# A change to a kernel

A Trainium2 kernel in Tile. Each change is traced through the code before it is run; then its result is given, and at the end why.

## The inputs

From the reference program:

~~~python
kernel_name = 'mk_seq_postln_d1_jaxref_r8_6560d0'
~~~

The reference program's inputs, by name, type and shape:

~~~text
L0_attn_x: float32 [8, 1024, 128]
L0_attn_in_proj_w: float32 [128, 772]
L0_attn_conv_w: float32 [4, 512]
L0_attn_conv_b: float32 [512]
L0_attn_norm_w: float32 [256]
L0_attn_out_proj_w: float32 [256, 128]
L0_attn_dt_bias: float32 [4]
L0_attn_A_log: float32 [4]
L0_attn_D: float32 [4]
L0_ffn_router_w: float32 [128, 14]
L0_ffn_rms_w: float32 [14, 128]
L0_ffn_w1: float32 [14, 128, 256]
L0_ffn_w2: float32 [14, 256, 128]
L0_ffn_rms_w_s: float32 [2, 128]
L0_ffn_w1_s: float32 [2, 128, 256]
L0_ffn_w2_s: float32 [2, 256, 128]
~~~

## The kernel

This version passes the check below. Parts that the changes do not touch are left out, as marked.

~~~python
from contextlib import ExitStack, nullcontext
import concourse.bass as bass
import concourse.tile as tile
from concourse import mybir
from concourse.masks import make_identity
from concourse._compat import with_exitstack
F32 = mybir.dt.float32
F16 = mybir.dt.float16
BF = mybir.dt.bfloat16
I32 = mybir.dt.int32
U32 = mybir.dt.uint32
AF = mybir.ActivationFunctionType
ALU = mybir.AluOpType
AX = mybir.AxisListType
PSUM = bass.MemoryType.PSUM
P = 128
NCK = 8
LB = P * NCK
NE = 14
XS = 256.0
HS = 4096.0
WS = 4096.0
class Stream:
    def __init__(self, gen, n, tc=None, boost=0):
        self.gen, self.n, self.done, self.alive = gen, float(n), 0, True
        self.tc, self.boost = tc, boost
        self.knot = (0, 0.0)
        self.off = 0.0
    def at(self):
        if self.off:
            return self.off + (1.0 - self.off) * self.done / self.n
        n0, f0 = self.knot
        if self.done < n0:
            return f0 * self.done / n0
        return f0 + (1.0 - f0) * (self.done - n0) / (self.n - n0)
    def step(self):
        try:
            with self.tc.high_priority(offset=self.boost) if self.boost else nullcontext():
                next(self.gen)
            self.done += 1
        except StopIteration:
            self.alive = False
def merge(streams):
    streams = [s for s in streams if s is not None]
    while True:
        live = [s for s in streams if s.alive]
        if not live:
            return
        min(live, key=lambda s: s.at()).step()
@with_exitstack
def mamba_moe_kernel(
# ... lines 52 to 70 left out
    segs=None,
    boosts=(100, 100),
    b3=100,
    fl=0.1,
# ... lines 75 to 79 left out
    offc=0.0,
    gd=True,
    m3=True,
    mt=True,
    L0=3,
    xl=2,
    es=0,
    sq=True,
    mk=False,
    sb=True,
    b9=1000,
    LL=3,
    NL=2,
    pre=(4, 6, 6),
    cs=3,
    ygb=5,
    rb=3,
# ... lines 97 to 104 left out
):
    nc = tc.nc
    NB = x.shape[0]
    if segs is None:
        segs = [2] * ((NB - 2) // 2) + [1] * (2 - NB % 2) if NB > 2 else [1] * NB
    seg_lo = [sum(segs[:i]) for i in range(len(segs))]
    seg_end = [lo + n - 1 for lo, n in zip(seg_lo, segs)]
    seg_of = [i for i, n in enumerate(segs) for _ in range(n)]
    xf = x.rearrange("b l d -> (b l) d")
    of = out.rearrange("b l d -> (b l) d")
    def pool(name, bufs, **kw):
        return ctx.enter_context(tc.tile_pool(name=name, bufs=bufs, **kw))
    cp = pool("const", 1)
    sp = pool("work", 2)
    pp = pool("ps", 1, space=PSUM)
    def psk(name):
        return pp.tile([P, 512], F32, tag="k", name=name, bufs=4)
    def psu(name):
        return pp.tile([P, 512], F32, tag="u", name=name, bufs=1)
    def pst(name):
        return pp.tile([P, 512], F32, tag="t", name=name, bufs=1)
    def mm(o, l, r, start=True, stop=True):
        return nc.tensor.matmul(o, lhsT=l, rhs=r, start=start, stop=stop)
    class Order:
# ... lines 129 to 131 left out
    def table(kind, bi):
        ins = bi.ins
        if Order.cur != kind:
            Order.prev, Order.group, Order.cur = Order.group, [], kind
        info = mybir.DependencyInfo(mybir.DependencyClass.NoSync, mybir.DependencyReason.DATA)
        deps = Order.prev if not Order.group else Order.group[:1]
        for d in deps:
            tc.add_manual_dep(ins, d.name, info, reason="activation table order")
        Order.group.append(ins)
        return bi
    def silu(o, i, scale=1.0):
        return table("S", nc.scalar.activation(o, i, AF.Silu, scale=scale))
    def exp(o, i, scale=1.0):
        return table("E", nc.scalar.activation(o, i, AF.Exp, scale=scale))
    marks = {}
    def behind(key):
        return tc.issue_after(marks[key]) if key in marks else nullcontext()
    B = [dict() for _ in range(NB)]
    def load_x(b):
        xT = B[b]["xT"] = sp.tile([P, 2, 2, 4, P], F16, tag="xT", name=f"xT{b}", bufs=3)
        for h in range(2):
            first = b == 0 and h == 1
            xt = sp.tile([P, 512], F32, tag="cq" if first else "xt", name=f"xt{b}_{h}", bufs=3 if first else 1)
# ... lines 155 to 157 left out
            x16 = sp.tile([P, 2, 512], F16, tag="yt" if first else "x16", name=f"x16_{b}_{h}", bufs=2 if first else 1)
            if b < xl:
                nc.scalar.activation(x16[:, 0, :], xt, AF.Copy, scale=XS)
                nc.vector.scalar_tensor_tensor(x16[:, 1, :], xt, XS, x16[:, 0, :], ALU.mult, ALU.subtract)
            else:
                nc.scalar.activation(xt, xt, AF.Copy, scale=XS)
                nc.scalar.copy(x16[:, 0, :], xt)
                nc.gpsimd.tensor_tensor(x16[:, 1, :], xt, x16[:, 0, :], ALU.subtract)
            marks["x"] = nc.sync.dma_start_transpose(xT[:, h].rearrange("p s c d -> p (s c) d"), x16.rearrange("p s n -> p (s n)")).ins
            yield
    wi_raw = sp.tile([P, 772], F32, tag="act", name="wi_raw", bufs=3)
    first_x = load_x(0)
    next(first_x)
    nc.sync.dma_start(wi_raw, in_w)
    next(first_x)
    ident = cp.tile([P, P], F32, name="ident")
    make_identity(nc, ident)
    cmask = sp.tile([P, P], F32, tag="cq", name="cmask", bufs=3)
    nc.gpsimd.memset(cmask, 1.0)
    nc.gpsimd.affine_select(out=cmask, in_=cmask, compare_op=ALU.is_ge, fill=0.0, base=0, pattern=[[1, P]], channel_multiplier=-1)
    tri_i = cp.tile([P, P], BF, name="tri_i")
    nc.vector.tensor_copy(tri_i, cmask)
    tri_s = cp.tile([P, P], BF, name="tri_s")
    nc.vector.tensor_tensor(tri_s, cmask, ident, ALU.subtract)
    ident_b = cp.tile([P, P], BF, name="ident_b")
    nc.vector.tensor_copy(ident_b, ident)
    negm = cp.tile([P, P], BF, name="negm")
    nc.gpsimd.memset(negm, 0.0)
    nc.gpsimd.affine_select(out=negm, in_=negm, compare_op=ALU.is_ge, fill=-30000.0, base=0, pattern=[[1, P]], channel_multiplier=-1)
    one_c = cp.tile([P, 1], F32, name="one_c")
    nc.vector.memset(one_c, 1.0)
    ones = cp.tile([P, P], BF, name="ones")
    nc.vector.memset(ones, 1.0)
    NR = 36
    sel = cp.tile([NR, 3, 4], BF, name="sel")
    nc.gpsimd.memset(sel, 0.0)
    for s in range(3):
        nc.gpsimd.affine_select(
            out=sel, in_=sel, compare_op=ALU.not_equal, fill=1.0, base=-4 * s, pattern=[[-12, 3], [-1, 4]], channel_multiplier=1
        )
    sel_e = cp.tile([NR, 2, P], BF, name="sel_e")
    nc.vector.tensor_copy(
        sel_e.rearrange("p q (a k) -> p (q a) k", a=2), sel[:, 2, :, None].to_broadcast([NR, 4, 64])
    )
    wi_s = sp.tile([P, 772], F32, tag="act", name="wi_s", bufs=3)
    nc.scalar.activation(wi_s, wi_raw, AF.Copy, scale=WS)
    wi = cp.tile([P, 2, 772], F16, name="wi")
    nc.vector.tensor_copy(wi[:, 0, :], wi_s)
    nc.vector.tensor_tensor(wi[:, 1, :], wi_s, wi[:, 0, :], ALU.subtract)
    dtb = cp.tile([P, 4], F32, name="dtb")
    nc.sync.dma_start(dtb, dt_bias.partition_broadcast(P))
    alog = cp.tile([P, 4], F32, name="alog")
    nc.sync.dma_start(alog, a_log.partition_broadcast(P))
    aneg = cp.tile([P, 4], F32, name="aneg")
    exp(aneg, alog)
    nc.vector.tensor_scalar_mul(aneg, aneg, -1.0)
    cw_raw = cp.tile([P, 4, 4], F32, name="cw_raw")
    for k in range(4):
        nc.sync.dma_start(cw_raw[:, k, :], conv_w[k].rearrange("(c p) -> p c", p=P))
    cw = cp.tile([P, 4, 4], F32, name="cw")
    nc.vector.tensor_scalar_mul(cw, cw_raw, 1.0 / (XS * WS))
    cb = cp.tile([P, 4], F32, name="cb")
    nc.sync.dma_start(cb, conv_b.rearrange("(c p) -> p c", p=P))
    drow = cp.tile([P, 4], F32, name="drow")
    nc.sync.dma_start(drow, d_skip.partition_broadcast(P))
    dvec = cp.tile([P, 2], F32, name="dvec")
    for k in range(2):
        nc.vector.tensor_copy(dvec[64 * k : 64 * k + 64, :], drow[64 * k : 64 * k + 64, k:4:2])
    nw = cp.tile([P, 2], F32, name="nw")
    nc.sync.dma_start(nw, norm_w.rearrange("(c p) -> p c", p=P))
    wo = cp.tile([P, 2, P], F32, name="wo")
# ... lines 229 to 231 left out
    wr_s = cp.tile([P, NE], F32, name="wr_s")
    nc.sync.dma_start(wr_s, router_w)
    nc.vector.tensor_scalar_mul(wr_s, wr_s, WS)
    wr = cp.tile([P, 2, NE], F16, name="wr")
    nc.vector.tensor_copy(wr[:, 0, :], wr_s)
    nc.vector.tensor_tensor(wr[:, 1, :], wr_s, wr[:, 0, :], ALU.subtract)
    rwr = cp.tile([P, NE + 2], F32, name="rwr")
    nc.sync.dma_start(rwr[:, 0:NE], rms_w.rearrange("e d -> d e"))
    nc.sync.dma_start(rwr[:, NE : NE + 2], rms_ws.rearrange("e d -> d e"))
    w1sh = cp.tile([P, 2, 2, 256], F16, name="w1sh")
    wdr = tc.dram_tile([NE * P, 512], F32, name="wdr")
    w2sh = cp.tile([P, 2, 2, P], F32, name="w2sh")
    nc.sync.dma_start(w2sh, w2s.rearrange("e (k p) d -> p e k d", p=P))
    rw4 = cp.tile([P, NE + 2], F32, name="rw4")
    nc.vector.tensor_scalar_mul(rw4, rwr, WS)
    def split_w1(src, ie, hi, lo):
        t = sp.tile([P, 256], F32, tag="yt", name=f"wp{ie}", bufs=2)
        nc.sync.dma_start(t, src)
        nc.scalar.activation(t, t, AF.Copy, scale=rw4[:, ie : ie + 1])
        nc.scalar.copy(hi, t)
        nc.gpsimd.tensor_tensor(lo, t, hi, ALU.subtract)
    def prep_stream():
        for e in range(2):
            split_w1(w1s[e], NE + e, w1sh[:, e, 0, :], w1sh[:, e, 1, :])
            yield
        for e in range(NE):
            w = sp.tile([P, 512], F32, tag="wt", name=f"we{e}", bufs=wb)
            wh = w[:, 0:256].bitcast(F16)
            split_w1(w1[e], e, wh[:, 0:256], wh[:, 256:512])
            nc.sync.dma_start(w[:, 256:512].rearrange("p (k d) -> p k d", d=P), w2[e].rearrange("(k p) d -> p k d", p=P))
            nc.sync.dma_start(wdr[e * P : (e + 1) * P, :], w)
            yield
    iota_i = cp.tile([P, NE], I32, name="iota_i")
    nc.gpsimd.iota(iota_i, pattern=[[1, NE]], base=0, channel_multiplier=0)
    iota_e = cp.tile([P, NE], F32, name="iota_e")
    nc.vector.tensor_copy(iota_e, iota_i)
    zrow = cp.tile([P, 256], F16, name="zrow")
    nc.gpsimd.memset(zrow, 0.0)
    slots = cp.tile([P, NB, 2, NCK], F32, name="slots")
    picks = cp.tile([P, NB, 2, NCK], F32, name="picks")
    gates = cp.tile([P, NB, 2, NCK], F32, name="gates")
    lall = cp.tile([P, 2, NCK, NE], F32, name="lall")
    mx8 = cp.tile([P, 2, NCK, 8], F32, name="mx8")
    magic = cp.tile([P, 16], I32, name="magic")
    nc.gpsimd.memset(magic, 0x5F3759DF)
    rtoks = [cp.tile([P, NCK, P], BF, name=f"rtok{i}") for i in range(1)]
    for r in rtoks:
        nc.gpsimd.memset(r, 0.0)
    xbufs, ybufs, cnts, ntls = [], [], [], []
    for i, n in enumerate(segs):
        nt = (2 * n * LB + NE * (P - 1)) // P
        xbufs.append(tc.dram_tile([nt * P, 256], F16, name=f"xbuf{i}"))
        ybufs.append(tc.dram_tile([nt * P, P], F32, name=f"ybuf{i}"))
        ntls.append(nt)
        ct = cp.tile([P, NE], F32, name=f"cnt{i}")
        nc.gpsimd.memset(ct, 0.0)
        cnts.append(ct)
    sidx = cp.tile([P, NB, 2, NCK], I32, name="sidx")
    resd = tc.dram_tile([NB * LB, P], F32, name="resd")
    def rsqrt(eng, y, a, n):
        t = sp.tile([P, 16], I32, tag="rsq_i", name="rsq_i", bufs=4)[:, 0:n]
        u = sp.tile([P, 16], F32, tag="rsq_u", name="rsq_u", bufs=4)[:, 0:n]
        nc.vector.tensor_scalar(t, a.bitcast(I32), 1, None, ALU.logical_shift_right)
        nc.vector.tensor_tensor(t, magic[:, 0:n], t, ALU.subtract)
        src = t.bitcast(F32)
        for k in range(3):
            eng.tensor_tensor(u, src, src, ALU.mult)
            eng.scalar_tensor_tensor(u, u, -0.5, a, ALU.mult, ALU.mult)
            eng.scalar_tensor_tensor(y, u, 1.5, src, ALU.add, ALU.mult)
            src = y
    tabs, scats = {}, {}
    def st1a(b):
        d = B[b]
        for _ in first_x if b == 0 else load_x(b):
            yield
        xT = d["xT"]
        if b in seg_lo:
            i = seg_lo.index(b)
            with behind("x"):
                nc.sync.dma_start(
                    xbufs[i].rearrange("(k p) d -> p k d", p=P), zrow[:, None, :].to_broadcast([P, ntls[i], 256])
                )
        yield
        pd = psk(f"pdt{b}")
        pdv = pd[:, 0:32].rearrange("p (c h) -> p c h", h=4)
        for c in range(NCK):
            for n, (i, j) in enumerate(((0, 0), (0, 1), (1, 0))):
                mm(pdv[:, c, :], xT[:, c // 4, i, c % 4, :], wi[:, j, 768:772], n == 0, n == 2)
        xd = sp.tile([P, NCK, 4], F32, tag="xd", name=f"xd{b}", bufs=2)
        nc.vector.scalar_tensor_tensor(xd, pdv, 1.0 / (XS * WS), dtb[:, None, :].to_broadcast([P, NCK, 4]), ALU.mult, ALU.add)
        d["xd"] = xd
        yield
    def soft(b):
        d = B[b]
        xd = d["xd"]
        shp = [P, NCK, 4]
        def t(n):
            return sp.tile(shp, F32, tag="sf_" + n, name=f"sf_{n}{b}", bufs=1)
        nab, u = t("nab"), t("u")
        nc.vector.scalar_tensor_tensor(nab, xd, -1.0, xd, ALU.mult, ALU.min)
        exp(u, nab)
        den, rec, s, s2, p = t("den"), t("rec"), t("s"), t("s2"), t("p")
        nc.vector.tensor_scalar_add(den, u, 2.0)
# ... lines 335 to 338 left out
        for k in (13, 11, 9, 7, 5, 3):
            nc.vector.scalar_tensor_tensor(p, p, 1.0 / k, s2, ALU.add, ALU.mult)
        nc.vector.scalar_tensor_tensor(p, p, 1.0, s, ALU.add, ALU.mult)
        mpos = t("mpos")
        nc.vector.tensor_scalar_max(mpos, xd, 0.0)
        dt = sp.tile(shp, F32, tag="dt", name=f"dt{b}", bufs=2)
        nc.vector.scalar_tensor_tensor(dt, p, 2.0, mpos, ALU.mult, ALU.add)
        d["dt"] = dt
        a, r = t("a"), t("r")
        nc.vector.tensor_tensor(a, dt, aneg[:, None, :].to_broadcast(shp), ALU.mult)
        nc.vector.tensor_scalar_max(a, a, -104.0)
        a3 = sp.tile([P, 3, 32], BF, tag="a3", name=f"a3_{b}", bufs=2)
        af, rf = a.rearrange("p c h -> p (c h)"), r.rearrange("p c h -> p (c h)")
        nc.vector.tensor_copy(a3[:, 0, :], af)
        nc.vector.tensor_tensor(rf, af, a3[:, 0, :], ALU.subtract)
        nc.vector.tensor_copy(a3[:, 1, :], rf)
        nc.vector.tensor_tensor(a3[:, 2, :], rf, a3[:, 1, :], ALU.subtract)
        pc = psu(f"pcum{b}")
        for k, w in ((0, tri_i), (1, ones)):
            for n in range(3):
                mm(pc[:, k * 32 : k * 32 + 32], w, a3[:, n, :], n == 0, n == 2)
        cum, tot = (pc[:, k * 32 : k * 32 + 32].rearrange("p (c h) -> p c h", h=4) for k in range(2))
        k3 = sp.tile([P, 3, NCK, 4], F32, tag="k3", name=f"k3_{b}", bufs=1)
        nc.vector.tensor_copy(k3[:, 0], cum)
        nc.vector.tensor_scalar_mul(k3[:, 1], cum, -1.0)
        exp(k3[:, 2], cum)
        wd = t("wd")
        nc.vector.tensor_tensor(wd, tot, k3[:, 0], ALU.subtract)
        ew = sp.tile(shp, F32, tag="ew", name=f"ew{b}", bufs=2)
        exp(ew, wd)
        d["ew"] = ew
        if b >= ex:
            nc.vector.tensor_tensor(ew, ew, dt, ALU.mult)
        et = sp.tile(shp, F32, tag="et", name=f"et{b}", bufs=2)
        exp(et, tot)
        d["et"] = et
        rt = rtoks[0]
        rv = rt[:, :, 0:NR].rearrange("p c (k s h) -> p s k c h", k=3, s=3)
        r3 = sp.tile([P, 3, NCK, 4], F32, tag="r3", name=f"r3_{b}", bufs=1)
        for k in range(3):
            nc.vector.tensor_copy(rv[:, 0, k], k3[:, k])
            nc.vector.tensor_tensor(r3[:, k], k3[:, k], rv[:, 0, k], ALU.subtract)
            nc.vector.tensor_copy(rv[:, 1, k], r3[:, k])
            marks["soft"] = nc.vector.tensor_tensor(rv[:, 2, k], r3[:, k], rv[:, 1, k], ALU.subtract).ins
        rT = sp.tile([P, NCK, P], BF, tag="rT", name=f"rT{b}", bufs=2)
        nc.sync.dma_start_transpose(rT, rt.rearrange("p c r -> p (c r)"))
        d["rT"] = rT
    def decay(b, c):
        d = B[b]
        rT = d["rT"]
        sg = psk(f"seg{b}_{c}")
        if not mk:
            mm(sg, ident_b, negm[:, None, :].to_broadcast([P, 4, P]), True, False)
        mm(sg, rT[0:NR, c, :], sel[:, 1, :, None].to_broadcast([NR, 4, P]), mk, False)
        for h in range(4):
            mm(sg[:, h * P : (h + 1) * P], sel[:, 0, h : h + 1].to_broadcast([NR, P]), rT[0:NR, c, :], False, h == 3)
        dm = sp.tile([P, 4, P], F32, tag="dm", name=f"dm{b}_{c}", bufs=8)
        exp(dm.rearrange("p h i -> p (h i)"), sg)
        d.setdefault("D", {})[c] = dm
    def gate_exp(b):
        t = sp.tile([P, NCK, NE], F32, tag="gl", name=f"gl{b}", bufs=1)
        nc.vector.tensor_tensor(t, lall[:, b % 2], mx8[:, b % 2, :, 0:1].to_broadcast([P, NCK, NE]), ALU.subtract)
        exp(t, t)
        z = sp.tile([P, NCK], F32, tag="gz", name=f"gz{b}", bufs=1)
        nc.vector.tensor_reduce(z, t, AX.X, ALU.add)
        e2 = sp.tile([P, NCK], F32, tag="ge", name=f"ge{b}", bufs=1)
        nc.vector.tensor_tensor(e2, mx8[:, b % 2, :, 1], mx8[:, b % 2, :, 0], ALU.subtract)
        exp(e2, e2)
        den = sp.tile([P, NCK], F32, tag="gd", name=f"gd{b}", bufs=1)
        nc.vector.scalar_tensor_tensor(den, z, 1e-9, e2, ALU.mult, ALU.add)
        nc.vector.tensor_scalar_add(den, den, 1.0)
        nc.vector.reciprocal(gates[:, b, 0, :], den)
        nc.vector.tensor_tensor(gates[:, b, 1, :], gates[:, b, 0, :], e2, ALU.mult)
    def proj(b, h, col, name):
        xT = B[b]["xT"]
        pb = psk(name)
        for n, (i, j) in enumerate(((0, 0), (0, 1), (1, 0))):
            mm(pb, wi[:, j, col : col + P], xT[:, h, i, :, :], n == 0, n == 2)
        return pb
    def st1b(b):
        d = B[b]
        xx = [sp.tile([P, LB], F32, tag="xx", name=f"xx{b}_{q}", bufs=5) for q in range(2)]
        bc = [sp.tile([P, LB], F32, tag="bc", name=f"bc{b}_{q}", bufs=4) for q in range(2)]
        d["x"], d["bc"] = xx, bc
        for q, cv in enumerate(xx + bc):
            if b == 0 and q == 3:
                raw = sp.tile([P, 2, LB], F32, tag="eb", name=f"raw{b}_{q}", bufs=1)[:, 0, :]
            else:
                raw = sp.tile([P, LB], F32, tag="act", name=f"raw{b}_{q}", bufs=3)
            for h in range(2):
                pb = proj(b, h, 256 + q * P, f"pj{b}_{q}_{h}")
                hs = slice(h * 512, (h + 1) * 512)
                nc.scalar.activation(cv[:, hs], pb, AF.Identity, bias=cb[:, q : q + 1], scale=cw[:, 0, q : q + 1])
                nc.scalar.copy(raw[:, hs], pb)
                yield
            for k in range(1, 4):
              with behind("soft") if b < cs else nullcontext():
                nc.vector.scalar_tensor_tensor(cv[:, k:], raw[:, : LB - k], cw[:, k, q : q + 1], cv[:, k:], ALU.mult, ALU.add)
                yield
            if b:
                silu(cv, cv)
            yield
        if b == 0:
            yield
            for cv in xx + bc:
                silu(cv, cv)
            yield
    def zgate(b, h):
        sz = sp.tile([P, 2, 512], F32, tag="sz", name=f"sz{b}_{h}", bufs=1)
        for q in range(2):
            silu(sz[:, q, :], proj(b, h, q * P, f"pz{b}_{h}_{q}"), scale=1.0 / (XS * WS))
        return sz
    def ssd(b):
        d = B[b]
        xx, bc, dt, ew, et, rT = d["x"], d["bc"], d["dt"], d["ew"], d["et"], d["rT"]
        eb = sp.tile([P, 2, LB], F32, tag="eb", name=f"eb{b}", bufs=1)
        for h in range(2):
            for q in range(2):
                pb = psk(f"peb{b}_{h}_{q}")
                mm(pb, sel_e[:, q], rT[0:NR, 4 * h : 4 * h + 4, :])
                nc.scalar.copy(eb[:, q, h * 512 : (h + 1) * 512], pb)
            yield
        S = None
        for c in range(NCK):
            if c % 4 == 1:
                sz = zgate(b, c // 4)
                yield
            cs = slice(c * P, (c + 1) * P)
            tr = pp.tile([P, 4, P], F32, tag="tr", name=f"tr{b}_{c}", bufs=1)
            for q in range(2):
                nc.tensor.transpose(tr[:, q, :], xx[q][:, cs], ident)
            nc.tensor.transpose(tr[:, 2, :], bc[0][:, cs], ident)
            mm(tr[:, 3, :], bc[0][:, cs], bc[1][:, cs])
            if mk:
                cbm = sp.tile([P, P], F32, tag="cbm", name=f"cbm{b}_{c}", bufs=1)
                nc.vector.tensor_tensor(cbm, tr[:, 3, :], tri_i, ALU.mult)
            xd = sp.tile([P, 256], F32, tag="xdt", name=f"xdt{b}_{c}", bufs=2)
            nc.vector.tensor_tensor(
                xd.rearrange("p (h k) -> p h k", h=4),
                tr[:, 0:2, :].rearrange("p q (a k) -> p (q a) k", a=2),
                dt[:, c, :, None].to_broadcast([P, 4, 64]),
                ALU.mult,
            )
            m = sp.tile([P, 4, P], F32, tag="mm", name=f"mm{b}_{c}", bufs=2)
            if mk:
                mi_ = nc.vector.scalar_tensor_tensor(
                    m, d["D"][c], 3e38, cbm[:, None, :].to_broadcast([P, 4, P]), ALU.min, ALU.mult
                )
            else:
                mi_ = nc.vector.tensor_tensor(m, d["D"][c], tr[:, 3:4, :].to_broadcast([P, 4, P]), ALU.mult)
            marks["dve"] = mi_.ins
            if c < NCK - 1:
                bt = sp.tile([P, P], F32, tag="bt", name=f"bt{b}_{c}", bufs=2)
                marks["act"] = nc.scalar.copy(bt, tr[:, 2, :]).ins
            yield
            py = pp.tile([P, 4, P], F32, tag="y", name=f"py{b}_{c}", bufs=1)
            for h in range(4):
                mm(py[(h % 2) * 64 : (h % 2) * 64 + 64, h // 2, :], xd[:, h * 64 : (h + 1) * 64], m[:, h, :])
            if c == 0:
                nc.vector.tensor_copy(eb[:, :, cs], py[:, 0:2, :])
            else:
                for q in range(2):
                    mm(py[:, 2 + q, :], S[:, q * P : (q + 1) * P], bc[1][:, cs])
                nc.vector.tensor_tensor(eb[:, :, cs], py[:, 2:4, :], eb[:, :, cs], ALU.mult)
                nc.vector.tensor_tensor(eb[:, :, cs], py[:, 0:2, :], eb[:, :, cs], ALU.add)
            yield
            if c < NCK - 1:
                xs = sp.tile([P, 256], F32, tag="xs", name=f"xs{b}_{c}", bufs=2)
                if b < ex:
                    marks["pool"] = nc.gpsimd.tensor_tensor(
                        xs.rearrange("p (h k) -> p h k", h=4),
                        xd.rearrange("p (h k) -> p h k", h=4),
                        ew[:, c, :, None].to_broadcast([P, 4, 64]),
                        ALU.mult,
                    ).ins
                else:
                    for h in range(4):
                        nc.scalar.activation(
                            xs[:, h * 64 : (h + 1) * 64],
                            tr[:, h // 2, (h % 2) * 64 : (h % 2) * 64 + 64],
                            AF.Copy,
                            scale=ew[:, c, h : h + 1],
                        )
                pu = psu(f"pu{b}_{c}")
                mm(pu[:, 0:256], bt, xs)
                Sn = sp.tile([P, 256], F32, tag="S", name=f"S{b}_{c}", bufs=2)
                if c == 0:
                    nc.scalar.copy(Sn, pu[:, 0:256])
                else:
                    sd = sp.tile([P, 256], F32, tag="sd", name=f"sd{b}_{c}", bufs=1)
                    (nc.gpsimd if b < es else nc.vector).tensor_tensor(
                        sd.rearrange("p (h k) -> p h k", h=4),
                        S.rearrange("p (h k) -> p h k", h=4),
                        et[:, c, :, None].to_broadcast([P, 4, 64]),
                        ALU.mult,
                    )
                    nc.vector.tensor_tensor(Sn, pu[:, 0:256], sd, ALU.add)
                S = Sn
            yield
            if c % 4 == 3:
                hs = slice((c - 3) * P, (c + 1) * P)
                for q in range(2):
                    nc.vector.scalar_tensor_tensor(xx[q][:, hs], xx[q][:, hs], dvec[:, q : q + 1], eb[:, q, hs], ALU.mult, ALU.add)
                    (nc.gpsimd if b < ey else nc.vector).tensor_tensor(xx[q][:, hs], xx[q][:, hs], sz[:, q, :], ALU.mult)
                yield
    def load_r(b):
        r = B[b]["r"] = sp.tile([P, NCK, P], F32, tag="r", name=f"r{b}", bufs=rb)
        with behind("x"):
            marks["sp"] = nc.sync.dma_start(r, xf[b * LB : (b + 1) * LB, :].rearrange("(c p) d -> p c d", p=P)).ins
    def st3(b):
        d = B[b]
# ... lines 550 to 552 left out
        st = sp.tile([P, NCK, 6], F32, tag="bn", name=f"bn{b}", bufs=2)
        mv = sp.tile([P, NCK, 2], F32, tag="mv", name=f"mv{b}", bufs=2)
        ssq = sp.tile([P, NCK], F32, tag="ssq", name=f"ssq{b}", bufs=2)
        if sq:
            pg = pst(f"pg{b}")
            for h in range(2):
                g2 = sp.tile([P, 2, 512], F32, tag="act", name=f"g2_{b}_{h}", bufs=3)
                for q in range(2):
                    nc.scalar.activation(g2[:, q, :], g[q][:, h * 512 : (h + 1) * 512], AF.Square)
                for c in range(4):
                    for q in range(2):
                        mm(pg[:, 4 * h + c : 4 * h + c + 1], g2[:, q, c * P : (c + 1) * P], one_c, q == 0, q == 1)
                yield
            src = pg[:, 0:NCK]
        else:
            for c in range(0, NCK, 2):
                pg = pst(f"pg{b}_{c}")
                for k in range(4):
                    nc.tensor.transpose(pg[:, k * P : (k + 1) * P], g[k % 2][:, (c + k // 2) * P : (c + k // 2 + 1) * P], ident)
                for k in range(2):
                    pk = pg[:, k * 256 : (k + 1) * 256]
                    nc.scalar.activation(pk, pk, AF.Square, accum_out=ssq[:, c + k : c + k + 1])
                yield
            src = ssq
        rs = sp.tile([P, NCK], F32, tag="rs", name=f"rs{b}", bufs=2)
        nc.vector.tensor_scalar(ssq, src, 1.0 / 256, 1e-5, ALU.mult, ALU.add)
        rsqrt(nc.vector, rs, ssq, NCK)
        yield
        for h in range(2):
            po = pst(f"po{b}_{h}")
            for k in range(4):
                c = 4 * h + k
                cs = slice(c * P, (c + 1) * P)
                for q in range(2):
                    mm(po[:, k * P : (k + 1) * P], g[q][:, cs], wo[:, q, :], q == 0, q == 1)
# ... lines 588 to 593 left out
        av = sp.tile([P, 2, NCK], F32, tag="av", name=f"av{b}", bufs=2)
# ... lines 595 to 597 left out
        ri = sp.tile([P, 2, NCK], F32, tag="ri", name=f"ri{b}", bufs=2)
        rsqrt(nc.vector, ri.rearrange("p a c -> p (a c)"), av.rearrange("p a c -> p (a c)"), 2 * NCK)
        sc = sp.tile([P, 3, NCK], F32, tag="sc", name=f"sc{b}", bufs=3)
# ... lines 601 to 605 left out
        hn16 = sp.tile([P, NCK, 2, P], F16, tag="hn16", name=f"hn16_{b}", bufs=max(segs))
        hnT = sp.tile([P, NCK, 2, P], F16, tag="hnT", name=f"hnT{b}", bufs=2)
# ... lines 608 to 626 left out
        mi = sp.tile([P, NCK, 8], U32, tag="mi", name=f"mi{b}", bufs=2)
# ... lines 628 to 633 left out
        oh = sp.tile([P, 2, NCK, NE], BF, tag="oh", name=f"oh{b}", bufs=1)
# ... lines 635 to 641 left out
        os_ = sp.tile([P, NCK, NE], BF, tag="os", name=f"os{b}", bufs=2)
# ... lines 643 to 652 left out
        base = cnts[seg]
        pe = sp.tile([P, NCK, NE], F32, tag="pe", name=f"pe{b}", bufs=1)
# ... lines 655 to 658 left out
        sl = sp.tile([P, 2, NCK, NE], F32, tag="sl", name=f"sl{b}", bufs=1)
# ... lines 660 to 690 left out
    def st3b(b):
        r, hnT, sc = B[b]["sh"]
        for h in range(2):
            acts = []
            for e in range(2):
                a = sp.tile([P, 2, 512], F32, tag="act", name=f"act{b}_{h}_{e}", bufs=3)
# ... lines 697 to 716 left out
    def seg_table(i):
        nt = ntls[i]
        ci = sp.tile([P, NE], I32, tag="tb_ci", name=f"tb_ci{i}", bufs=1)
        nc.vector.tensor_scalar_add(ci, cnts[i], 127.0)
        nc.vector.tensor_scalar(ci, ci, 7, None, ALU.logical_shift_right)
        ntp = sp.tile([P, NE], F32, tag="tb_ntf", name=f"tb_ntf{i}", bufs=1)
        nc.vector.tensor_copy(ntp, ci)
        one = sp.tile([P, NE], F32, tag="tb_one", name=f"tb_one{i}", bufs=1)
        nc.vector.memset(one, 1.0)
        tcp = sp.tile([P, NE], F32, tag="tb_tcum", name=f"tb_tcum{i}", bufs=1)
        nc.vector.tensor_tensor_scan(tcp, one, ntp, 0.0, ALU.mult, ALU.add)
        tbase = sp.tile([P, NE], F32, tag="tb_base", name=f"tb_base{i}", bufs=1)
        nc.vector.tensor_tensor(tbase, tcp, ntp, ALU.subtract)
        nc.vector.tensor_scalar_mul(tbase, tbase, float(P))
        ki = sp.tile([1, nt], I32, tag="tb_ki", name=f"tb_ki{i}", bufs=1)
        nc.gpsimd.iota(ki, pattern=[[1, nt]], base=0, channel_multiplier=0)
        kf = sp.tile([1, nt], F32, tag="tb_kf", name=f"tb_kf{i}", bufs=1)
        nc.vector.tensor_copy(kf, ki)
        ge = sp.tile([1, nt, NE], BF, tag="coh", name=f"tb_ge{i}", bufs=1)
# ... lines 736 to 738 left out
        ek = sp.tile([1, nt], F32, tag="tb_ek", name=f"tb_ek{i}", bufs=1)
        nc.vector.tensor_reduce(ek, ge, AX.X, ALU.add)
        texp = sp.tile([1, nt], I32, tag="tb_texp", name=f"tb_texp{i}", bufs=2)
# ... lines 742 to 744 left out
    def place(b, tbase):
        bshape = [P, 2 * NCK, NE]
        oh = sp.tile(bshape, F32, tag="coh", name=f"coh{b}", bufs=1)
# ... lines 748 to 754 left out
        df = sp.tile([P, 2 * NCK], F32, tag="df", name=f"df{b}", bufs=1)
# ... lines 756 to 759 left out
    def tiles(i, texp):
        nt, xb, yb = ntls[i], xbufs[i], ybufs[i]
        G = 4
        starts = list(range(0, nt, G))
        pre = {}
        def stage(q):
# ... lines 766 to 777 left out
            hT = sp.tile([P, 2, G * P], F16, tag="hT", name=f"hT{i}_{t0}", bufs=2)
            with behind("sp") if spm else nullcontext():
                tr_ = nc.sync.dma_start_transpose(hT[:, :, 0 : g * P], xb[t0 * P : (t0 + g) * P, :])
            if q == 0 and q0:
                tc.add_manual_dep(
# ... lines 783 to 788 left out
            for sci in scats[i]:
                tc.add_manual_dep(tr_.ins, sci.name, info, reason="reads the scattered rows")
            ws = []
            with tc.issue_after(tr_.ins):
                for k in range(g):
                    w = sp.tile([P, 512], F32, tag="wt", name=f"wt{i}_{t0}_{k}", bufs=wb)
# ... lines 795 to 797 left out
            y = sp.tile([P, G, P], F32, tag="yt", name=f"yt{i}_{t0}", bufs=2)
            pre[q] = (g, hT, ws, y)
        def first(q, t):
# ... lines 801 to 815 left out
            a = sp.tile([P, 4, P], F32, tag="ract", name=f"ra{i}_{t0}_{t}", bufs=2)
# ... lines 817 to 848 left out
    def combs(i, _):
        yb = ybufs[i]
        todo = []
        def gather(b, c):
            late = Order.step >= NB
            yg = sp.tile([P, 2, P], F32, tag="dm" if late else "yg", name=f"yg{b}_{c}", bufs=8 if late else ygb)
            for j in range(2):
              with behind("scat" if "scat" in marks else "pool"):
                nc.gpsimd.indirect_dma_start(
                    out=yg[:, j, :], out_offset=None, in_=yb, in_offset=bass.IndirectOffsetOnAxis(ap=sidx[:, b, j, c : c + 1], axis=0)
                )
            return yg
        def add(b, c, yg, q, st, mv):
            k = c % 4
            with behind("dve"):
                for j in range(2):
                    nc.vector.scalar_tensor_tensor(q[:, k, :], yg[:, j, :], gates[:, b, j, c : c + 1], q[:, k, :], ALU.mult, ALU.add)
                nc.vector.bn_stats(st[:, k, :], q[:, k, :])
                nc.vector.bn_aggr(mv[:, k, :], st[:, k, :])
        def scales(b, h, mv):
            sc = sp.tile([P, 3, 4], F32, tag="csc", name=f"csc{b}_{h}", bufs=2)
            with behind("dve"):
                nc.vector.tensor_scalar_add(sc[:, 0, :], mv[:, :, 1], 1e-5)
                rsqrt(nc.vector, sc[:, 1, :], sc[:, 0, :], 4)
                nc.vector.scalar_tensor_tensor(sc[:, 2, :], mv[:, :, 0], -1.0, sc[:, 1, :], ALU.mult, ALU.mult)
            return sc
# ... lines 875 to 892 left out
        for b in range(seg_lo[i], seg_lo[i] + segs[i]):
            for c in range(NCK):
                h = c // 4
                if c % 4 == 0:
                    late = Order.step >= NB
                    q = sp.tile([P, 4, P], F32, tag="bc" if late else "cq", name=f"cq{b}_{h}", bufs=4 if late else 3)
# ... lines 899 to 902 left out
                    st = sp.tile([P, 4, 6], F32, tag="cbn", name=f"cbn{b}_{h}", bufs=2)
                    mv = sp.tile([P, 4, 2], F32, tag="cmv", name=f"cmv{b}_{h}", bufs=2)
                yg = gather(b, c)
                LAG = LL if Order.step >= NB else L0
# ... lines 907 to 916 left out
        while pend:
# ... lines 918 to 922 left out
            yield
    def S_(f, b, n, boost=0):
        return Stream(f(b), n, tc, boost) if 0 <= b < NB else None
    arr = [lo + n + 1 for lo, n in zip(seg_lo, segs)] + [NB + 2, NB + 3]
    work = {}
    for i, n in enumerate(segs):
        work.setdefault(arr[i], []).append((tiles, i, 2 * (-(-ntls[i] // 2)) + 1, arr[i + 1]))
        work.setdefault(arr[i + 1], []).append((combs, i, NCK * n + max(L0, LL) + NL + 1, arr[i + 2]))
    back = []
    N3 = 18 if sq else 20
    prep = prep_stream()
    def run(gen, n):
        for _ in range(n):
            if next(gen, gen) is gen:
                return
            yield
    for s in range(-2, NB + 3):
        Order.step = s
        if 0 <= s - 1 < NB:
            load_r(s - 1)
        if 0 <= s + 1 < NB and s != 0:
            soft(s + 1)
        if 0 < s < NB:
            for c in range(NCK):
                decay(s, c)
        if 0 <= s - 2 < NB and not (gd and s == NB):
            if gd and s == NB + 1:
                gate_exp(s - 3)
            gate_exp(s - 2)
        st3s = S_(st3, s - 1, N3 + (0 if s - 1 not in seg_end else NCK * segs[seg_of[s - 1]]), b3 if s == NB else boosts[1])
        if st3s is not None:
            st3s.knot = (N3, (fl if s == NB else fx) if s - 1 in seg_end else fn)
            if st3s.n == N3:
                st3s.n = N3 + 0.001
        streams = [S_(ssd, s, 38, boosts[0]), S_(st1b, s + 1, 24), S_(st1a, s + 2, 5), st3s, S_(st3b, s - 2, 18, b9 if s == NB + 1 else 0)]
        if -1 <= s < len(pre) - 1:
            streams.append(Stream(run(prep, pre[s + 1]), pre[s + 1]))
        back += [[f(i, tabs[i]), left, end, "t", off] if f is tiles else [f(i, tabs[i]), left, end, "c"] for f, i, left, end in work.get(s, [])]
        for p in back:
            n = -(-p[1] // (p[2] - s))
            p[1] -= n
            streams.append(Stream(run(p[0], n), n))
            if len(p) == 5:
                streams[-1].off = p.pop()
            if s == NB and p[3] == "c":
                streams[-1].off = offc
        if s == -1:
            first = streams[1].gen
            for _ in range(24):
                next(first)
            if NB > 1:
                for _ in streams[2].gen:
                    pass
                soft(1)
            for c in range(NCK):
                decay(0, c)
            for _ in first:
                pass
            streams = streams[3:]
        merge(streams)
        back = [p for p in back if p[1] > 0]
_INS = [
# ... lines 985 to 1001 left out
def kernel(**inputs):
# ... lines 1003 to 1007 left out
    for name in _INS:
        a = np.ascontiguousarray(inputs[name])
        arrays[f"in_{name}_dram"] = a
        args.append(nc.dram_tensor(f"in_{name}_dram", a.shape, mybir.dt.from_np(a.dtype), kind="ExternalInput").ap())
    shape = inputs["L0_attn_x"].shape
    args.append(nc.dram_tensor("out_0_dram", shape, F32, kind="ExternalOutput").ap())
# ... lines 1014 to 1018 left out
~~~

## The check

Each version is built for the chip and then run in the instruction-level simulator with its race detector on. The run must end, and the outputs must be finite and agree with the reference within bounds. A version can fail by a data race, a semaphore race, a deadlock, NaN or inf, wrong values, a read of memory that it has not written, or a refusal by the build. The simulator fills memory that was never written with NaN and refuses most reads of bytes that still belong to an earlier tile. Tile gives a tile its slot at its first write; tiles of one tag take their slots in the order in which the code first writes them, while other ready work may be reordered; a deadlock over slots is found when the kernel is built. The race detector takes semaphore waits and drains, with what follows from them, as order. Queue order serves between TensorE's matmuls and transposes, except in the row-tile case below; on another engine it does not order a compute instruction's write after an earlier compute instruction's read, whatever the distance. It also counts as data races, when nothing orders them, two engines on one PSUM bank and 32-partition quadrant, reads included; two matmuls from different row tiles of one tiling mode into one bank and quadrant; and two Pool instructions in which different Q7 cores both read or both write the same 16 partitions, the cores being counted from each operand's start partition. A wait on an engine's compute instruction covers its earlier compute instructions. Most reads of SBUF or PSUM bytes last written under another tensor's name are refused, padding included.

## Change 1, to the kernel above

~~~diff
--- before.py
+++ after.py
@@ -82,9 +82,13 @@
     m3=True,
     mt=True,
     L0=3,
+    ca=2,
+    cb_=6,
+    ns=36,
     xl=2,
     es=0,
     sq=True,
+    sqt="ract",
     mk=False,
     sb=True,
     b9=1000,
@@ -181,24 +185,34 @@
     nc.vector.tensor_tensor(tri_s, cmask, ident, ALU.subtract)
     ident_b = cp.tile([P, P], BF, name="ident_b")
     nc.vector.tensor_copy(ident_b, ident)
-    negm = cp.tile([P, P], BF, name="negm")
-    nc.gpsimd.memset(negm, 0.0)
-    nc.gpsimd.affine_select(out=negm, in_=negm, compare_op=ALU.is_ge, fill=-30000.0, base=0, pattern=[[1, P]], channel_multiplier=-1)
+    if not mk:
+        negm = cp.tile([P, P], BF, name="negm")
+        nc.gpsimd.memset(negm, 0.0)
+        nc.gpsimd.affine_select(out=negm, in_=negm, compare_op=ALU.is_ge, fill=-30000.0, base=0, pattern=[[1, P]], channel_multiplier=-1)
     one_c = cp.tile([P, 1], F32, name="one_c")
     nc.vector.memset(one_c, 1.0)
     ones = cp.tile([P, P], BF, name="ones")
     nc.vector.memset(ones, 1.0)
-    NR = 36
-    sel = cp.tile([NR, 3, 4], BF, name="sel")
+    sel = cp.tile([P, 2, 4], BF, name="sel")
     nc.gpsimd.memset(sel, 0.0)
-    for s in range(3):
-        nc.gpsimd.affine_select(
-            out=sel, in_=sel, compare_op=ALU.not_equal, fill=1.0, base=-4 * s, pattern=[[-12, 3], [-1, 4]], channel_multiplier=1
-        )
-    sel_e = cp.tile([NR, 2, P], BF, name="sel_e")
+    for k in range(4):
+        for j in range(3):
+            nc.gpsimd.affine_select(
+                out=sel,
+                in_=sel,
+                compare_op=ALU.not_equal,
+                fill=1.0,
+                base=-32 * k - 4 * j,
+                pattern=[[0, 2], [-1, 4]],
+                channel_multiplier=1,
+            )
+    nc.vector.tensor_scalar_mul(sel[:, 1, :], sel[:, 1, :], -1.0)
+    sel_e = cp.tile([P, 2, P], BF, name="sel_e")
     nc.vector.tensor_copy(
-        sel_e.rearrange("p q (a k) -> p (q a) k", a=2), sel[:, 2, :, None].to_broadcast([NR, 4, 64])
+        sel_e.rearrange("p q (a k) -> p (q a) k", a=2), sel[:, 0, :, None].to_broadcast([P, 4, 64])
     )
+    def rows(c):
+        return slice(32 * (c % 4), 32 * (c % 4) + 12)
     wi_s = sp.tile([P, 772], F32, tag="act", name="wi_s", bufs=3)
     nc.scalar.activation(wi_s, wi_raw, AF.Copy, scale=WS)
     wi = cp.tile([P, 2, 772], F16, name="wi")
@@ -274,9 +288,8 @@
     mx8 = cp.tile([P, 2, NCK, 8], F32, name="mx8")
     magic = cp.tile([P, 16], I32, name="magic")
     nc.gpsimd.memset(magic, 0x5F3759DF)
-    rtoks = [cp.tile([P, NCK, P], BF, name=f"rtok{i}") for i in range(1)]
-    for r in rtoks:
-        nc.gpsimd.memset(r, 0.0)
+    rtok = cp.tile([P, NCK, 32], BF, name="rtok")
+    nc.gpsimd.memset(rtok, 0.0)
     xbufs, ybufs, cnts, ntls = [], [], [], []
     for i, n in enumerate(segs):
         nt = (2 * n * LB + NE * (P - 1)) // P
@@ -321,7 +334,7 @@
         nc.vector.scalar_tensor_tensor(xd, pdv, 1.0 / (XS * WS), dtb[:, None, :].to_broadcast([P, NCK, 4]), ALU.mult, ALU.add)
         d["xd"] = xd
         yield
-    def soft(b):
+    def soft1(b):
         d = B[b]
         xd = d["xd"]
         shp = [P, NCK, 4]
@@ -358,40 +371,47 @@
             for n in range(3):
                 mm(pc[:, k * 32 : k * 32 + 32], w, a3[:, n, :], n == 0, n == 2)
         cum, tot = (pc[:, k * 32 : k * 32 + 32].rearrange("p (c h) -> p c h", h=4) for k in range(2))
-        k3 = sp.tile([P, 3, NCK, 4], F32, tag="k3", name=f"k3_{b}", bufs=1)
-        nc.vector.tensor_copy(k3[:, 0], cum)
-        nc.vector.tensor_scalar_mul(k3[:, 1], cum, -1.0)
-        exp(k3[:, 2], cum)
-        wd = t("wd")
-        nc.vector.tensor_tensor(wd, tot, k3[:, 0], ALU.subtract)
-        ew = sp.tile(shp, F32, tag="ew", name=f"ew{b}", bufs=2)
-        exp(ew, wd)
-        d["ew"] = ew
+        cs_ = t("cum")
+        nc.vector.tensor_copy(cs_, cum)
+        ewt = sp.tile([P, 2, NCK, 4], F32, tag="ewt", name=f"ewt{b}", bufs=2)
+        nc.vector.tensor_tensor(ewt[:, 0], tot, cs_, ALU.subtract)
+        nc.vector.tensor_copy(ewt[:, 1], tot)
+        d["ewt"] = ewt
+        rv = rtok[:, :, 0:12].rearrange("p c (s h) -> p s c h", s=3)
+        r = t("r2")
+        nc.vector.tensor_copy(rv[:, 0], cs_)
+        nc.vector.tensor_tensor(r, cs_, rv[:, 0], ALU.subtract)
+        nc.vector.tensor_copy(rv[:, 1], r)
+        marks["soft"] = nc.vector.tensor_tensor(rv[:, 2], r, rv[:, 1], ALU.subtract).ins
+        rT = sp.tile([P, 2, P], BF, tag="rT", name=f"rT{b}", bufs=2)
+        nc.sync.dma_start_transpose(rT, rtok.rearrange("p c r -> p (c r)"))
+        d["rT"] = rT
+    def soft2(b):
+        d = B[b]
+        ewt = d["ewt"]
+        exp(ewt, ewt)
         if b >= ex:
-            nc.vector.tensor_tensor(ew, ew, dt, ALU.mult)
-        et = sp.tile(shp, F32, tag="et", name=f"et{b}", bufs=2)
-        exp(et, tot)
-        d["et"] = et
-        rt = rtoks[0]
-        rv = rt[:, :, 0:NR].rearrange("p c (k s h) -> p s k c h", k=3, s=3)
-        r3 = sp.tile([P, 3, NCK, 4], F32, tag="r3", name=f"r3_{b}", bufs=1)
-        for k in range(3):
-            nc.vector.tensor_copy(rv[:, 0, k], k3[:, k])
-            nc.vector.tensor_tensor(r3[:, k], k3[:, k], rv[:, 0, k], ALU.subtract)
-            nc.vector.tensor_copy(rv[:, 1, k], r3[:, k])
-            marks["soft"] = nc.vector.tensor_tensor(rv[:, 2, k], r3[:, k], rv[:, 1, k], ALU.subtract).ins
-        rT = sp.tile([P, NCK, P], BF, tag="rT", name=f"rT{b}", bufs=2)
-        nc.sync.dma_start_transpose(rT, rt.rearrange("p c r -> p (c r)"))
-        d["rT"] = rT
+            nc.vector.tensor_tensor(ewt[:, 0], ewt[:, 0], d["dt"], ALU.mult)
+        d["ew"], d["et"] = ewt[:, 0], ewt[:, 1]
+    def reach(b, h):
+        rT = B[b]["rT"]
+        eb = sp.tile([P, 2, 512], F32, tag="eb", name=f"eb{b}_{h}", bufs=2)
+        for q in range(2):
+            pb = psk(f"peb{b}_{h}_{q}")
+            for k in range(4):
+                mm(pb[:, k * P : (k + 1) * P], sel_e[rows(k), q], rT[rows(k), h, :])
+            exp(eb[:, q, :], pb)
+        B[b].setdefault("eb", {})[h] = eb
     def decay(b, c):
         d = B[b]
         rT = d["rT"]
         sg = psk(f"seg{b}_{c}")
         if not mk:
             mm(sg, ident_b, negm[:, None, :].to_broadcast([P, 4, P]), True, False)
-        mm(sg, rT[0:NR, c, :], sel[:, 1, :, None].to_broadcast([NR, 4, P]), mk, False)
+        rw = rows(c)
+        mm(sg, rT[rw, c // 4, :], sel[rw, 1, :, None].to_broadcast([12, 4, P]), mk, False)
         for h in range(4):
-            mm(sg[:, h * P : (h + 1) * P], sel[:, 0, h : h + 1].to_broadcast([NR, P]), rT[0:NR, c, :], False, h == 3)
+            mm(sg[:, h * P : (h + 1) * P], sel[rw, 0, h : h + 1].to_broadcast([12, P]), rT[rw, c // 4, :], False, h == 3)
         dm = sp.tile([P, 4, P], F32, tag="dm", name=f"dm{b}_{c}", bufs=8)
         exp(dm.rearrange("p h i -> p (h i)"), sg)
         d.setdefault("D", {})[c] = dm
@@ -422,7 +442,7 @@
         d["x"], d["bc"] = xx, bc
         for q, cv in enumerate(xx + bc):
             if b == 0 and q == 3:
-                raw = sp.tile([P, 2, LB], F32, tag="eb", name=f"raw{b}_{q}", bufs=1)[:, 0, :]
+                raw = sp.tile([P, 2, 512], F32, tag="eb", name=f"raw{b}_{q}", bufs=2).rearrange("p a n -> p (a n)")
             else:
                 raw = sp.tile([P, LB], F32, tag="act", name=f"raw{b}_{q}", bufs=3)
             for h in range(2):
@@ -448,18 +468,33 @@
         for q in range(2):
             silu(sz[:, q, :], proj(b, h, q * P, f"pz{b}_{h}_{q}"), scale=1.0 / (XS * WS))
         return sz
+    def phase_a(b):
+        for c in range(4, NCK):
+            decay(b, c)
+        reach(b, 1)
+        if 0 <= b - 2:
+            gate_exp(b - 2)
+        if b + 1 < NB:
+            soft1(b + 1)
+    def phase_b(b):
+        if b + 1 < NB:
+            soft2(b + 1)
+            for c in range(4):
+                decay(b + 1, c)
+            reach(b + 1, 0)
     def ssd(b):
         d = B[b]
-        xx, bc, dt, ew, et, rT = d["x"], d["bc"], d["dt"], d["ew"], d["et"], d["rT"]
-        eb = sp.tile([P, 2, LB], F32, tag="eb", name=f"eb{b}", bufs=1)
-        for h in range(2):
-            for q in range(2):
-                pb = psk(f"peb{b}_{h}_{q}")
-                mm(pb, sel_e[:, q], rT[0:NR, 4 * h : 4 * h + 4, :])
-                nc.scalar.copy(eb[:, q, h * 512 : (h + 1) * 512], pb)
-            yield
+        xx, bc, dt, ew, et = d["x"], d["bc"], d["dt"], d["ew"], d["et"]
         S = None
         for c in range(NCK):
+            if c == ca:
+                phase_a(b)
+                yield
+            if c == cb_:
+                phase_b(b)
+                yield
+            eb = d["eb"][c // 4]
+            es_ = slice((c % 4) * P, (c % 4 + 1) * P)
             if c % 4 == 1:
                 sz = zgate(b, c // 4)
                 yield
@@ -495,12 +530,12 @@
             for h in range(4):
                 mm(py[(h % 2) * 64 : (h % 2) * 64 + 64, h // 2, :], xd[:, h * 64 : (h + 1) * 64], m[:, h, :])
             if c == 0:
-                nc.vector.tensor_copy(eb[:, :, cs], py[:, 0:2, :])
+                nc.vector.tensor_copy(eb[:, :, es_], py[:, 0:2, :])
             else:
                 for q in range(2):
                     mm(py[:, 2 + q, :], S[:, q * P : (q + 1) * P], bc[1][:, cs])
-                nc.vector.tensor_tensor(eb[:, :, cs], py[:, 2:4, :], eb[:, :, cs], ALU.mult)
-                nc.vector.tensor_tensor(eb[:, :, cs], py[:, 0:2, :], eb[:, :, cs], ALU.add)
+                nc.vector.tensor_tensor(eb[:, :, es_], py[:, 2:4, :], eb[:, :, es_], ALU.mult)
+                nc.vector.tensor_tensor(eb[:, :, es_], py[:, 0:2, :], eb[:, :, es_], ALU.add)
             yield
             if c < NCK - 1:
                 xs = sp.tile([P, 256], F32, tag="xs", name=f"xs{b}_{c}", bufs=2)
@@ -538,7 +573,7 @@
             if c % 4 == 3:
                 hs = slice((c - 3) * P, (c + 1) * P)
                 for q in range(2):
-                    nc.vector.scalar_tensor_tensor(xx[q][:, hs], xx[q][:, hs], dvec[:, q : q + 1], eb[:, q, hs], ALU.mult, ALU.add)
+                    nc.vector.scalar_tensor_tensor(xx[q][:, hs], xx[q][:, hs], dvec[:, q : q + 1], eb[:, q, :], ALU.mult, ALU.add)
                     (nc.gpsimd if b < ey else nc.vector).tensor_tensor(xx[q][:, hs], xx[q][:, hs], sz[:, q, :], ALU.mult)
                 yield
     def load_r(b):
@@ -556,12 +591,14 @@
         if sq:
             pg = pst(f"pg{b}")
             for h in range(2):
-                g2 = sp.tile([P, 2, 512], F32, tag="act", name=f"g2_{b}_{h}", bufs=3)
+                g2 = []
                 for q in range(2):
-                    nc.scalar.activation(g2[:, q, :], g[q][:, h * 512 : (h + 1) * 512], AF.Square)
+                    t = sp.tile([P, 512], F32, tag=sqt, name=f"g2_{b}_{h}_{q}", bufs={"ract": 2, "cq": 3, "yt": 2, "act": 3}[sqt])
+                    nc.scalar.activation(t, g[q][:, h * 512 : (h + 1) * 512], AF.Square)
+                    g2.append(t)
                 for c in range(4):
                     for q in range(2):
-                        mm(pg[:, 4 * h + c : 4 * h + c + 1], g2[:, q, c * P : (c + 1) * P], one_c, q == 0, q == 1)
+                        mm(pg[:, 4 * h + c : 4 * h + c + 1], g2[q][:, c * P : (c + 1) * P], one_c, q == 0, q == 1)
                 yield
             src = pg[:, 0:NCK]
         else:
@@ -940,13 +977,10 @@
         Order.step = s
         if 0 <= s - 1 < NB:
             load_r(s - 1)
-        if 0 <= s + 1 < NB and s != 0:
-            soft(s + 1)
-        if 0 < s < NB:
-            for c in range(NCK):
-                decay(s, c)
-        if 0 <= s - 2 < NB and not (gd and s == NB):
-            if gd and s == NB + 1:
+        if s == -1:
+            soft1(0)
+        if NB + (1 if gd else 0) <= s < NB + 2:
+            if gd and NB > 1:
                 gate_exp(s - 3)
             gate_exp(s - 2)
         st3s = S_(st3, s - 1, N3 + (0 if s - 1 not in seg_end else NCK * segs[seg_of[s - 1]]), b3 if s == NB else boosts[1])
@@ -954,7 +988,7 @@
             st3s.knot = (N3, (fl if s == NB else fx) if s - 1 in seg_end else fn)
             if st3s.n == N3:
                 st3s.n = N3 + 0.001
-        streams = [S_(ssd, s, 38, boosts[0]), S_(st1b, s + 1, 24), S_(st1a, s + 2, 5), st3s, S_(st3b, s - 2, 18, b9 if s == NB + 1 else 0)]
+        streams = [S_(ssd, s, ns, boosts[0]), S_(st1b, s + 1, 24), S_(st1a, s + 2, 5), st3s, S_(st3b, s - 2, 18, b9 if s == NB + 1 else 0)]
         if -1 <= s < len(pre) - 1:
             streams.append(Stream(run(prep, pre[s + 1]), pre[s + 1]))
         back += [[f(i, tabs[i]), left, end, "t", off] if f is tiles else [f(i, tabs[i]), left, end, "c"] for f, i, left, end in work.get(s, [])]
@@ -973,9 +1007,7 @@
             if NB > 1:
                 for _ in streams[2].gen:
                     pass
-                soft(1)
-            for c in range(NCK):
-                decay(0, c)
+            phase_b(-1)
             for _ in first:
                 pass
             streams = streams[3:]
~~~

### Trace

1. Hunks in order.
- Signature: adds `ca=2`, `cb_=6`, `ns=36`, `sqt="ract"`.
- Constants: `negm` becomes conditional on `mk`. `sel` goes from [36,3,4] to [P,2,4], `sel_e` becomes [P,2,P], and `rows(c)` is new.
- `rtok` is [P,8,32] BF in place of [P,8,128].
- `soft` splits into `soft1` (new `cum`, `ewt`, `r2`, `rT` [P,2,P]) and `soft2` (exponentials).
- `reach` is new: tag `eb`, [P,2,512], bufs 2; PSUM tag `k`.
- `decay` takes 12-row slices of `rT` and `sel`.
- `st1b`: the `raw` tile for b=0, q=3 uses the new `eb` shape.
- `phase_a` and `phase_b` are new. `ssd` calls them at c=2 and c=6 and indexes `eb` by half.
- `st3`: `g2` becomes two [P,512] tiles of tag `ract`.
- Main loop: `soft1(0)` at s=-1, a reduced `gate_exp` block, `ns`, and `phase_b(-1)`.

2. Constants. With `mk=False`, `negm` still exists for `decay`. In `sel`, each `affine_select` evaluates p - 32k - 4j - h, and a zero there receives fill 1. For k=3, j=2, h=3 that is p=107, so rows 32k..32k+11 hold three identity blocks of four columns. `pattern=[[0, 2], [-1, 4]]` fills both copies, and the second is then negated. `memset` writes all 128 partitions first. `sel_e` copies from `sel[:, 0]`, 4 heads by 64, into 2x128. Values and initialisation hold.

3. Does the transpose layout match `rows`? The input is `rtok.rearrange("p c r -> p (c r)")`, 128 x 256, and column c*32+r lands in block c//4 at partition 32*(c%4)+r. For c=5, r=0..11 gives block 1, partitions 32..43, and `rows(5)` is slice(32,44). For c=7 it is 96..107, block 1. Columns 12..31 of each chunk were zeroed by `nc.gpsimd.memset(rtok, 0.0)`. `rv` orders (s h), so r=4s+h, which agrees with `sel`. The dtype is 2-byte and the partition count 128, within the DMA transpose limits.

4. Values in `soft1` and `soft2`. `ewt[:, 0]` gets tot - cum and `ewt[:, 1]` gets tot; both halves are written before `exp(ewt, ewt)`. `d["dt"]` is set in `soft1`, ahead of `soft2`. `ewt` has two slots: `ewt` of b+1 is written at c=2 of step b while block b's is still read, and block b-1's is finished. This closes.

5. Program order. At s=-1, `soft1(0)` reads `xd0`, which `st1a(0)` wrote at s=-2. `phase_b(-1)` runs `soft2(0)`, decay of chunks 0..3 and `reach(0, 0)`. In `ssd(0)`, c=0 and c=1 read D[0], D[1] and eb[0]. At c=2 `phase_a` builds D[4..7], eb[1] and `soft1(1)`; `xd1` was produced at s=-1 by draining `streams[2].gen`. At c=6 `phase_b` prepares block 1, chunks 0..3. For the last block b+1<NB is false, so neither `soft` call runs. Every read has an earlier writer.

6. Can slots lock? `dm` has 8: decay(0,0..7) fills them, and decay(1,0..3) at c=6 needs those of chunks 0..3, whose reads ended by c=3. The next `phase_a` needs chunks 4..7 of block 0, finished by then. `eb` has 2: raw0_3, eb0_0, then eb0_1 onto raw's slot (raw is read only in `st1b(0)`, done earlier), then eb1_0 onto eb0_0, whose last read is the c=3 epilogue, ahead of c=6. `ract` has 2, and `g2` takes two that are both consumed by the matmuls following them. No cycle appears; the other `ract` user in `first` is partly left out.

7. `gate_exp`. `phase_a(b)` covers b-2, up to NB-3. At s=NB+1 the block runs s-3=NB-2 and s-2=NB-1. At step b, `st3(b-1)` writes parity (b-1)%2 of `lall` while `gate_exp(b-2)` reads b%2, so they stay distinct; `combs` for a segment starts a step after the gates exist. This closes, with part of `st3` and `combs` left out.

8. `decay` under the new row slices. For c=1 the matmuls into one `sg` bank are: `ident_b` with K=128 (full array), `rT[32:44]` with K=12 (row group 32), then four with `sel[32:44]` in the same row group. Only one 32-row tile is used per bank, and the full-array matmul is another tiling mode. Accumulation: the first has start=True over all 512 columns and the rest add. The output is -cum_j + cum_i plus the mask, as intended. The next user of the slot waits on the `exp` reader. No conflict inside one `sg`.

9. `reach` asks the same question with a different answer to check:
`pb = psk(...)`, then `for k in range(4): mm(pb[:, k * P : (k + 1) * P], sel_e[rows(k), q], rT[rows(k), h, :])`.
`pb` is [P,512] F32, 2048 bytes, exactly one bank. For k=0 operands start at partition 0, K=12, output columns 0..127. For k=1 they start at 32, columns 128..255. For k=2, at 64; for k=3, at 96. Output partitions are 0..127 each time, so all four quadrants are written by each. The Trainium skill's TensorE page says the row position follows from where `lhsT`/`rhs` start in SBUF, so these are row tiles 0, 32, 64, 96. With K=12 and 128 output columns, the matmuls share one 32-row tiling mode.

10. Does anything order them? The columns are disjoint, but the bank and quadrants are the same. The PSUM page states that different row tiles may not access one bank at the same time and that software must synchronise them. TensorE queue order does not serve here, since small matmuls on different row groups run concurrently. Tile gives two TensorE instructions queue order only, which is not enough across row tiles. Inputs `sel_e` and `rT` were ready before k=0, so k=1 carries no wait that covers k=0; `exp(eb[:, q, :], pb)` comes only after all four. The removed `peb` code used one matmul, `rT[0:NR, 4 * h : 4 * h + 4, :]`, in one row position, so this exposure is new.

11. Is it met on every schedule? `phase_b(-1)` calls `reach(0, 0)` unconditionally at s=-1 for q=0 and q=1, and every later block repeats it. Reordering by priority can place other matmuls between, but those add no wait on the k=0 matmul's completion. Numerically the start flags only clear bits, and nothing accumulates in `pb`, so the values themselves would be right.

12. Remaining places. `raw` for q=3 is [P,2,512] flattened to 1024 columns, the same extent as before. In `ssd`, `es_` spans the half's 512 columns, and `eb[:, q, :]` matches `hs`. The `ns=36` count affects only pacing. SBUF shrinks: `rtok` and `rT` fall fourfold, `k3` and `r3` go, and `eb` stays at 8 KiB. Operand starts 0/32/64/96 are legal, so no refusal by the build is visible.

13. Weighing. The build looks clean, slots progress and values agree. The one fault is the four row tiles writing one PSUM bank in `reach`, unordered, on the first call. Forecast: the race detector reports two matmuls from different row tiles in one bank and quadrant.

Verdict before the run: it fails with a data race (chance of passing: 5 in 100).

### Result

The version failed with a data race.

~~~text
PsumBankConflict: PSUM bank conflict (core 0): PE WRITE(peb0_0_0_456) and the earlier PE WRITE(peb0_0_0_456) both use PSUM bank 1, partitions 0-31, and nothing orders them: the earlier instruction is PE instruction #182 and engine PE is only synchronized with PE instructions through #156. PSUM collision: two Tensor Engine matmuls from different row tiles (stationary operands at SBUF partitions 0 and 32, tiling mode 32x128) write the same PSUM bank quadrant (partitions 0-127 and 0-127) without ordering. The PE array runs different row tiles of one tiling mode concurrently; on trn2 this is NRT error 1004 (PSUM_COLLISION) at 4 or more fp32 columns per matmul and silently wrong sums at 1-2 columns.
Prior Instruction I-457 :  PE Matmult wait:S[Activation_49]>=38 out=[dt.float32@peb0_0_0_456_set:[[512, 128], [1, 128]]] in=[dt.bfloat16@rT0_308_set:[[256, 12], [1, 128]], dt.bfloat16@sel_e_141_set:[[256, 12], [1, 128]]] start_tensor_calc=True stop_tensor_calc=True tile_size=(32, 128) tile_position=(0, 0) ldweights=False 
Current Instruction I-458 :  PE Matmult out=[dt.float32@peb0_0_0_456_set+128:[[512, 128], [1, 128]]] in=[dt.bfloat16@rT0_308_set+8192:[[256, 12], [1, 128]], dt.bfloat16@sel_e_141_set+8192:[[256, 12], [1, 128]]] start_tensor_calc=True stop_tensor_calc=True tile_size=(32, 128) tile_position=(32, 0) ldweights=False 
~~~

## Trying a fix

Steps 9 and 10 found it. `peb0_0_0_456` is `pb` of `reach(0, 0)` with `q=0`; I-457 is `k=0` at position (0, 0), I-458 is `k=1` at (32, 0), both in bank 1. The repair must give all four matmuls one row position, with zeros masking other chunks.

~~~diff
--- before.py
+++ after.py
@@ -208,8 +208,11 @@
             )
     nc.vector.tensor_scalar_mul(sel[:, 1, :], sel[:, 1, :], -1.0)
-    sel_e = cp.tile([P, 2, P], BF, name="sel_e")
-    nc.vector.tensor_copy(
-        sel_e.rearrange("p q (a k) -> p (q a) k", a=2), sel[:, 0, :, None].to_broadcast([P, 4, 64])
-    )
+    sel_e = cp.tile([P, 4, 2, P], BF, name="sel_e")
+    nc.vector.memset(sel_e, 0.0)
+    for k in range(4):
+        nc.vector.tensor_copy(
+            sel_e[32 * k : 32 * k + 32, k].rearrange("p q (a k) -> p (q a) k", a=2),
+            sel[32 * k : 32 * k + 32, 0, :, None].to_broadcast([32, 4, 64]),
+        )
     def rows(c):
         return slice(32 * (c % 4), 32 * (c % 4) + 12)
@@ -400,5 +403,5 @@
             pb = psk(f"peb{b}_{h}_{q}")
             for k in range(4):
-                mm(pb[:, k * P : (k + 1) * P], sel_e[rows(k), q], rT[rows(k), h, :])
+                mm(pb[:, k * P : (k + 1) * P], sel_e[:, k, q], rT[:, h, :])
             exp(eb[:, q, :], pb)
         B[b].setdefault("eb", {})[h] = eb
~~~

Each `reach` matmul now contracts all 128 partitions, so the four share one row tile and queue order serves. Plane `k` of `sel_e` is zero outside its 32 rows, and `rT` is fully written and finite, so the sums stay the same. `decay` keeps one row position per bank beside its full-array mask. `sel_e` grows by 1536 bytes per partition, less than `rT` and `rtok` gave up. A later fault hidden by the first stop, perhaps in left-out code, is the remaining risk. Chance of passing: 87 in 100.

The patched version passed the check.

The run confirms that the `reach` conflict is gone and that the layout of `sel_e` gives right values; the patched version was not run on a chip. The patch cures the fault: every matmul into `pb` uses the full array, where queue order serves. It gives up the 12-row contraction and any overlap of row tiles in `reach`, and 1536 bytes per partition. The try said that the repair must give all four matmuls one row position; that is one repair, and a separate PSUM bank for each row tile, or a wait between the matmuls, would also meet the rule. `decay` keeps its row slices, one row tile per bank.

## Why change 1 failed

The deciding rule comes from the message and the Trainium skill's PSUM page: different row tiles may not access one PSUM bank at the same time, and software must order them. Before the change each `peb` bank was filled by one matmul on `rT[0:NR, ...]`, so only one row tile wrote it.

A chip would be harmed: the message and the PSUM page give error 1004 at 4 or more fp32 columns, and each of these matmuls has 128.

The trace in hindsight. The forecast was right, and steps 9 and 10 decided it. One clause proves false, without bearing on the verdict: step 7 says that `combs` for a segment starts a step after the gates exist. With the default `segs`, the segment that ends at block NB-2 gets its gates from `gate_exp(s - 3)` at s=NB+1, the same step in which its `combs` starts; the order holds because `gate_exp` is called before `merge`. Step 11's "add no wait" about interposed matmuls was a guess and was not needed, as the message says of the reported pair that nothing orders them, and prints no wait on I-458. Steps 6 and 7 leaned partly on left-out lines (`first`, `st3`, `combs`). The patched version keeps the slot and gate code they examined and passed, which settles those doubts as far as the simulator goes. The trace named no second fault, and the patched run showed none.

To carry over. When a change starts matmul operands at different partitions, so that the matmuls fall on different row tiles of one tiling mode (32 rows or 64), check whether those row tiles write one PSUM bank and quadrant with no wait between them; disjoint columns and TensorE queue order do not protect them.
